# A change to a kernel

A Trainium2 kernel in raw Bass. Each change is traced through the code before it is run; then its result is given, and at the end why.

## The inputs

From the reference program:

~~~python
kernel_name = 'mk_adaln_d2_jaxref_r8_fe24c0'
~~~

The reference program's inputs, by name, type and shape:

~~~text
L0_attn_x: float32 [4, 1024, 128]
L0_attn_W_attn: float32 [128, 384]
L0_attn_b_attn: float32 [384]
L0_attn_W_proj: float32 [128, 128]
L0_attn_b_proj: float32 [128]
L0_ffn_gate_w: float32 [8, 128]
L0_ffn_experts_gate_up: float32 [8, 352, 128]
L0_ffn_experts_down: float32 [8, 128, 176]
L0_ffn_shared_gate_w: float32 [352, 128]
L0_ffn_shared_up_w: float32 [352, 128]
L0_ffn_shared_down_w: float32 [128, 352]
L0_ffn_shared_expert_gate_w: float32 [1, 128]
L0_c: float32 [4, 128]
L0_wmod: float32 [128, 768]
L1_attn_in_W: float32 [128, 128]
L1_attn_in_b: float32 [128]
L1_attn_log_dt: float32 [128]
L1_attn_C: float32 [128, 32, 2]
L1_attn_log_A_real: float32 [128, 32]
L1_attn_A_imag: float32 [128, 32]
L1_attn_D_skip: float32 [128]
L1_attn_glu_W: float32 [256, 128]
L1_attn_glu_b: float32 [256]
L1_attn_out_W: float32 [128, 128]
L1_attn_out_b: float32 [128]
L1_ffn_Wg: float32 [8, 128]
L1_ffn_W1: float32 [8, 352, 128]
L1_ffn_W2: float32 [8, 352, 128]
L1_ffn_W3: float32 [8, 128, 352]
L1_c: float32 [4, 128]
L1_wmod: float32 [128, 768]
~~~

## The kernel

This version passes the check below. Parts that the changes do not touch are left out, as marked.

~~~python
from contextlib import ExitStack
import numpy as np
import concourse.bass as bass
from concourse import mybir
F32 = mybir.dt.float32
BF16 = mybir.dt.bfloat16
U32 = mybir.dt.uint32
ALU = mybir.AluOpType
ACT = mybir.ActivationFunctionType
AX = mybir.AxisListType
P = 128
NB, T, C = 4, 1024, 128
TOK = NB * T
NT = TOK // P
TPB = T // P
ST = 512
NH, HD = 16, 8
HQ = 4
# ... lines 19 to 25 left out
def wait_before(eng, reg, sem, value, met):
    if isinstance(value, int):
        eng.wait_ge(sem, value)
        return
    eng.reg_mov(reg, value)
    eng.wait_ge(met, 1)
    eng.wait_ge(sem, reg)
def semaphore_of(nc, phase, name):
    s = phase.enter_context(nc.semaphore(name))
    phase.callback(nc.sync.sem_clear, s)
    return s
def after(eng, sem, n):
    if not (isinstance(n, int) and n <= 0):
        eng.wait_ge(sem, n)
def staged(eng, count, *stages, unroll=2):
    deep = max(delay for delay, f in stages)
    first = 1 + deep // unroll
    def tick(i, u):
        for delay, f in stages:
            j, v = i + (u - delay) // unroll, (u - delay) % unroll
            if not (isinstance(j, int) and not 0 <= unroll * j + v < count):
                f(j, v)
    for t in range(unroll * first):
        tick(t // unroll, t % unroll)
    with eng.Fori(first, count // unroll) as i:
        for u in range(unroll):
# ... lines 52 to 57 stand in the diff
    def __init__(self, eng, sem, base=0):
        self.eng, self.sem, self.base, self.n = eng, sem, base, 0
    def __call__(self, ins):
        self.n += 1
        ins.then_inc(self.sem, 1)
        self.eng.wait_ge(self.sem, self.base + self.n)
# ... lines 64 to 67 left out
        ins = v.bn_stats(st[:, u, :], x[:, u, :])
# ... lines 69 to 76 left out
def setup_phase(nc, w, d):
    with ExitStack() as ctx:
        sb = lambda n, s, t=F32: ctx.enter_context(nc.sbuf_tensor(n, s, t))
        ps = lambda n, s, t=F32: ctx.enter_context(nc.psum_tensor(n, s, t))
        sem = lambda n: semaphore_of(nc, ctx, n)
# ... lines 82 to 90 left out
        c_in, x_in, attn_in, cst_in = sem("c_in"), sem("x_in"), sem("attn_in"), sem("cst_in")
# ... lines 92 to 96 left out
        with nc.Block() as block:
            @block.sync
            def _(sp):
# ... lines 100 to 106 left out
                sp.dma_start(w.ident[:], d.ident).then_inc(attn_in, 16)
                sp.dma_start(w.bv[:], d.b_attn[2 * C:].rearrange("(o c) -> o c", o=1).to_broadcast([P, C])).then_inc(cst_in, 16)
                sp.dma_start(w.bo[:], d.b_proj.rearrange("(o c) -> o c", o=1).to_broadcast([P, C])).then_inc(cst_in, 16)
                sp.dma_start(w.wo[:], d.w_proj).then_inc(cst_in, 16)
# ... lines 111 to 122 stand in the diff
                pool.wait_ge(zero_set, 1)
                pool.iota(w.empty[:, :, C:C + 1].bitcast(U32), pattern=[[1, NSLOT], [0, 1]], base=2 * TOK,
                          channel_multiplier=NSLOT).then_inc(zero_set, 1)
            @block.scalar
            def _(act):
                act.wait_ge(c_in, 64)
                nc.scalar.activation(csS[:], csT[:], ACT.Silu).then_inc(silu_done, 1)
                act.wait_ge(vst, 8)
                nc.scalar.activation(w.t1[:], w.t1[:], ACT.Sqrt).then_inc(root_done, 1)
# ... lines 132 to 197 left out
def qkv_phase(nc, w, d):
    with ExitStack() as ctx:
        sb = lambda n, s, t=F32: ctx.enter_context(nc.sbuf_tensor(n, s, t))
        ps = lambda n, s, t=F32: ctx.enter_context(nc.psum_tensor(n, s, t))
        sem = lambda n: semaphore_of(nc, ctx, n)
# ... lines 203 to 252 left out
            def _(pool):
                def sin(b, u):
                    pool.wait_ge(qk_out, 4 * (2 * b + u) + 4)
                    sinb = w.rope[:, 1:2, u * ST:(u + 1) * ST].to_broadcast([P, 2, ST])
                    nc.gpsimd.tensor_tensor(raw[u][:, 2:4, :], raw[u][:, 2:4, :], sinb, ALU.mult).then_inc(sin_done, 1)
                staged(pool, NS, (0, sin))
# ... lines 259 to 295 left out
                def transpose(b, u):
                    s = 2 * b + u
                    pe.wait_ge(norm_done, s + 1)
                    after(pe, h_done, s - 1)
                    for j in range(4):
                        ins = nc.tensor.transpose(pT[:, u, j * C:(j + 1) * C], xn[u][:, j, :], w.ident[:])
                    ins.then_inc(tr_done, 1)
# ... lines 303 to 326 left out
SITEMS = ([(0, [0, 1, 2, 3], 128), (1, [0, 1, 2, 3], 256), (2, [0, 1], 512), (2, [2, 3], 512), (3, [0, 1], 512), (3, [2, 3], 512)]
# ... lines 328 to 344 left out
def attention_phase(nc, w, d):
    with ExitStack() as ctx:
        sb = lambda n, s, t=F32: ctx.enter_context(nc.sbuf_tensor(n, s, t))
        ps = lambda n, s, t=F32: ctx.enter_context(nc.psum_tensor(n, s, t))
        sem = lambda n: semaphore_of(nc, ctx, n)
# ... lines 350 to 387 left out
        with nc.Block() as block:
# ... lines 389 to 588 left out
            def _(dve):
# ... lines 590 to 607 left out
                def max_item(n, p):
                    src = ready()
# ... lines 610 to 613 left out
                def o_item(t, half):
                    src = ready()[:, 0:ST].rearrange("p (x h e) -> p x h e", x=4, h=HQ)
                    nc.vector.reciprocal(rec[half][:], src[:, :, :, HD]).then_inc(rec_done, 1)
                    dve.wait_ge(rec_done, 2 * t + half + 1)
                    dst = (w.y[:, t] if isinstance(t, int) else w.y[:, bass.ds(t, 1)][:, 0])[:, half * 4:half * 4 + 4, :]
# ... lines 619 to 642 left out
def project_phase(nc, w, d):
    with ExitStack() as ctx:
        sb = lambda n, s, t=F32: ctx.enter_context(nc.sbuf_tensor(n, s, t))
        ps = lambda n, s, t=F32: ctx.enter_context(nc.psum_tensor(n, s, t))
        sem = lambda n: semaphore_of(nc, ctx, n)
# ... lines 648 to 653 left out
        with nc.Block() as block:
            @block.scalar
            def _(act):
                def rows(b, u):
# ... lines 658 to 665 left out
                def transpose(b, u):
                    s = 2 * b + u
                    pe.wait_ge(y_in, s + 1)
                    after(pe, y_T, s - 1)
                    for j in range(4):
                        ins = nc.tensor.transpose(pT[:, u, j * C:(j + 1) * C], ys[u][:, j, :], w.ident[:])
                    ins.then_inc(y_tr, 1)
# ... lines 673 to 681 left out
            def _(dve):
# ... lines 683 to 687 left out
                def residual(b, u):
# ... lines 689 to 693 left out
                    g4 = w.gate[:, 0, bass.ds(b, 1), :].to_broadcast([P, 4, C])
                    link(nc.vector.tensor_tensor(o[u][:], o[u][:], g4, ALU.mult))
# ... lines 696 to 709 stand in the diff
            def _(act):
                act.wait_ge(st_step, 8)
# ... lines 712 to 814 stand in the diff
    with ExitStack() as ctx:
        sb = lambda n, s, t=F32: ctx.enter_context(nc.sbuf_tensor(f"{n}_{layer}", s, t))
        sem = lambda n: semaphore_of(nc, ctx, f"{n}_{layer}")
# ... lines 818 to 822 left out
        with ExitStack() as banks:
            ps = lambda n, s, t=F32: banks.enter_context(nc.psum_tensor(f"{n}_{layer}", s, t))
# ... lines 825 to 827 left out
            with nc.Block() as block:
                @block.vector
                def _(dve):
                    def rows(b, u):
# ... lines 832 to 848 left out
                def _(pool):
                    def keep(b, u):
                        pool.wait_ge(h_done, 2 * b + u + 1)
                        nc.gpsimd.tensor_copy(w.h[:, bass.ds(b * TPB + u * 4, 4), 0:C], hs[u][:]).then_inc(h_kept, 1)
                    nc.gpsimd.iota(w.h[:, :, C:C + 1].bitcast(U32), pattern=[[P, NT], [0, 1]], base=0, channel_multiplier=1)
                    staged(pool, 2 * NB, (0, keep))
# ... lines 855 to 894 left out
        nt = sb("nt", [P, NE])
        off = sb("off", [P, NE])
# ... lines 897 to 905 stand in the diff
            pg = ps("pg", [P, 2, 2, ST])
# ... lines 907 to 913 stand in the diff
        with nc.Block() as block:
            @block.vector
            def _(dve):
# ... lines 917 to 951 left out
                link(v.tensor_reduce(nt[:], bsum[:].rearrange("p (e t) -> p e t", e=NE), AX.X, ALU.add))
                link(v.tensor_scalar(nt[:], nt[:], 63.5, 1.0 / P, ALU.add, ALU.mult))
                link(v.tensor_scalar(nt[:], nt[:], 12582912.0, 12582912.0, ALU.add, ALU.subtract))
# ... lines 955 to 962 stand in the diff
                link(v.tensor_tensor(excl[:], excl[:], pp[:, 0, 0:NE * NT].rearrange("p (e t) -> p e t", e=NE), ALU.add))
# ... lines 964 to 967 left out
                dve.sem_inc(slots_done, 1)
                def product(i, u):
                    n = turn(i, u)
                    cw = cols[u % M]
                    dve.wait_ge(s_done, n + 1)
                    after(dve, d_ps, n - 1)
                    v.tensor_tensor(hid[u % 2][0:cw, :], sg[u % 2][0:cw, :], pg[0:cw, u % 2, 1, :], ALU.mult).then_inc(hid_done, 1)
# ... lines 975 to 977 left out
            def _(act):
                def silu(i, u):
                    n = turn(i, u)
                    cw = cols[u % M]
                    act.wait_ge(g_ps, n + 1)
                    after(act, hid_done, n - 1)
# ... lines 984 to 996 stand in the diff
                def up(i, u):
                    n, m = turn(i, u), u % M
# ... lines 999 to 1002 left out
                    ins.then_inc(g_ps, 1)
                def down(i, u):
                    n, m, h = turn(i, u), u % M, u // M
                    pe.wait_ge(hid_done, n + 1)
                    if m == 0:
                        after(pe, sh_out, 2 * i + h - 1)
                    for j in range(4):
                        ins = nc.tensor.matmul(pd[:, h, j * C:(j + 1) * C], hid[u % 2][0:cols[m], j * P:(j + 1) * P],
                                               w.shd[0:cols[m], m, :], start=m == 0 and j == 0, stop=m == M - 1, skip_group_check=True)
                    ins.then_inc(d_ps, 1)
# ... lines 1013 to 1029 stand in the diff
                pool.wait_ge(scattered[1], 16 * NT)
def experts_phase(nc, w, d, layer):
    I = (176, 352)[layer]
    cols = chunks_of(I)
    M = len(cols)
    with ExitStack() as ctx:
# ... lines 1036 to 1045 stand in the diff
        pg = ps("epg", [P, 2, 2, ST])
        ph = ps("eph", [P, 2, ST])
        pd = ps("epd", [P, ST])
# ... lines 1049 to 1055 stand in the diff
        def rows_of(a, n):
            v = a.rearrange("(i p) c -> i p c", p=P)
            return v[n] if const(n) else v[bass.ds(n, 1)][0]
        def loop(eng, step):
            for u in range(UN):
                step(u, u)
# ... lines 1062 to 1079 stand in the diff
                def step(n, u):
                    if not (const(n) and n < UN):
                        sp.wait_ge(y_out[u], (16 // UN) * (n - u))
                    sp.dma_start(xt[u][:], rows_of(d.xg[layer], n)).then_inc(x_in[u], 16)
                loop(sp, step)
            @block.gpsimd
            def _(pool):
                count = pool.alloc_register(f"y_count_{layer}")
                def step(n, u):
                    wait_before(pool, count, y_done, n + 1, in_ps)
                    nc.gpsimd.indirect_dma_start(out=d.yk, out_offset=bass.IndirectOffsetOnAxis(ap=xt[u][:, C:C + 1].bitcast(U32), axis=0),
                                                 in_=yo[u][:], in_offset=None).then_inc(y_out[u], 16)
# ... lines 1092 to 1095 left out
            def _(act):
                def x_copy(n, u):
                    act.wait_ge(in_ps, n + 1)
                    nc.scalar.copy(xT[u][:], pT[:, 0:P]).then_inc(in_T, 1)
                def silu(n, u):
                    act.wait_ge(up_ps, n + 1)
                    nc.scalar.activation(sg[u % 2][:], g_of(u % 2), ACT.Silu).then_inc(s_done, 1)
                def y_copy(n, u):
# ... lines 1104 to 1119 stand in the diff
                        ins = nc.vector.tensor_copy(hidT[u % 2][0:88, :, :], ph[0:88, u % 2, 0:M * P].rearrange("p (m c) -> p m c", m=M))
                    else:
                        nc.vector.tensor_copy(hidT[u % 2][:, 0:2, :], ph[:, u % 2, 0:2 * P].rearrange("p (m c) -> p m c", m=2))
# ... lines 1123 to 1129 stand in the diff
                    if const(n):
                        pe.wait_ge(x_in[u], 16 * (n // UN + 1))
                    else:
                        pe.wait_ge(x_in[u], (16 // UN) * (n - u) + 16)
# ... lines 1134 to 1140 stand in the diff
                    for k in range(2):
                        rhs = wt[:, 0, k * I:(k + 1) * I] if layer == 0 else wt[:, k, :]
# ... lines 1143 to 1145 left out
                def t_hid(n, u):
                    pe.wait_ge(hid_done, n + 1)
# ... lines 1148 to 1168 stand in the diff
        sem = lambda n: semaphore_of(nc, ctx, f"{n}_{layer}")
# ... lines 1170 to 1176 stand in the diff
                for s in range(2 * NB):
                    u = s % 4
                    if s >= 4:
                        act.wait_ge(x_done, s - 3)
                    for k in range(2):
                        at = k * TOK + s * ST
                        act.dma_start(gat[k][u][:], d.yk[at:at + ST, :].rearrange("(j p) c -> p j c", p=P)).then_inc(got[u], 16)
            @block.vector
            def _(dve):
                v = nc.vector
                for s in range(2 * NB):
# ... lines 1188 to 1202 stand in the diff
            @block.sync
            def _(sp):
                if layer == 1:
                    xo = d.out.rearrange("b (n p) c -> p (b n) c", p=P)
                    for s in range(2 * NB):
                        sp.wait_ge(x_done, s + 1)
                        sp.dma_start(xo[:, 4 * s:4 * s + 4, :], w.x[:, 4 * s:4 * s + 4, :]).then_inc(stored, 16)
                    sp.wait_ge(stored, 16 * 2 * NB)
NSTATE = 32
CG = P // NSTATE
NG = C // CG
LW = P + 1
GI = 4
# ... lines 1216 to 1244 left out
def s4_coefficients(nc, w, d, m):
# ... lines 1246 to 1248 left out
    with ExitStack() as ctx:
        sb = lambda n, s, t=F32: ctx.enter_context(nc.sbuf_tensor(n, s, t))
        ps = lambda n, s, t=F32: ctx.enter_context(nc.psum_tensor(n, s, t))
        sem = lambda n: semaphore_of(nc, ctx, n)
# ... lines 1253 to 1269 left out
        s_in, w_tr, w_out, c_step, e_done, z_done, co_out, rows_in, cols_ps, m_done, sin_done = (sem(n) for n in (
# ... lines 1271 to 1378 left out
def s4_input(nc, w, d, m):
    inT, inb, u_all, h_keep = (m[k] for k in ("inT", "inb", "u_all", "h_keep"))
    with ExitStack() as ctx:
        sb = lambda n, s, t=F32: ctx.enter_context(nc.sbuf_tensor(n, s, t))
        ps = lambda n, s, t=F32: ctx.enter_context(nc.psum_tensor(n, s, t))
        sem = lambda n: semaphore_of(nc, ctx, n)
# ... lines 1385 to 1412 left out
            def _(pool):
                def keep(b, u):
                    pool.wait_ge(h_done, 2 * b + u + 1)
                    nc.gpsimd.tensor_copy(h_keep[:, bass.ds(b * TPB + u * 4, 4), :], hs[u][:]).then_inc(h_kept, 1)
                staged(pool, 2 * NB, (0, keep))
            @block.scalar
            def _(act):
                def transposed(b, u):
                    s = 2 * b + u
                    act.wait_ge(tr_done, s + 1)
                    after(act, u_ps, s - 1)
                    nc.scalar.copy(hT[u][:], pT[:, u, :]).then_inc(hT_done, 1)
                staged(act, 2 * NB, (0, transposed))
            @block.tensor
            def _(pe):
                def transpose(b, u):
                    s = 2 * b + u
                    pe.wait_ge(h_done, s + 1)
                    after(pe, hT_done, s - 1)
                    for j in range(4):
                        ins = nc.tensor.matmul(pT[:, u, j * C:(j + 1) * C], hs[u][:, j, :], w.flip[:], start=True, stop=True)
                    ins.then_inc(tr_done, 1)
# ... lines 1435 to 1447 left out
        sb = lambda n, s, t=F32: ctx.enter_context(nc.sbuf_tensor(n, s, t))
        ps = lambda n, s, t=F32: ctx.enter_context(nc.psum_tensor(n, s, t))
        sem = lambda n: semaphore_of(nc, ctx, n)
# ... lines 1451 to 1458 left out
        w_in = [sem(f"sw_in{u}") for u in range(2)]
# ... lines 1460 to 1550 left out
def s4_output(nc, w, d, m):
    powr, h_c, u_all, y_all = (m[k] for k in ("powr", "h_c", "u_all", "y_all"))
    NI = NG // GI
    CI = GI * CG
    with ExitStack() as ctx:
        sb = lambda n, s, t=F32: ctx.enter_context(nc.sbuf_tensor(n, s, t))
        ps = lambda n, s, t=F32: ctx.enter_context(nc.psum_tensor(n, s, t))
        sem = lambda n: semaphore_of(nc, ctx, n)
# ... lines 1559 to 1561 left out
        py = ps("py", [P, 2, ST])
        w_in = [sem(f"yw_in{u}") for u in range(2)]
        z_set, hd_done, y_ps, y_out = sem("z_set"), sem("hd_done"), sem("y_ps"), sem("y_out4")
        with nc.Block() as block:
            @block.sync
            def _(sp):
                def load(i, u):
                    n = 2 * i + u
                    after(sp, y_ps, n - 1)
                    sp.dma_start(wr[u][:], powr[:, :, bass.ds(n * GI, GI), :]).then_inc(w_in[u], 16)
                    src = bass.AP(d.kpad.tensor, n * (CI * 2 * P) + 1, [[1, P], [2 * P, CI], [1, P]])
                    sp.dma_start(tz[u][:], src).then_inc(w_in[u], 16)
                staged(sp, NI, (0, load))
# ... lines 1575 to 1607 left out
            def _(act):
                count = act.alloc_register("gelu_count")
                def gelu(i, u):
                    n = 2 * i + u
                    wait_before(act, count, y_ps, n + 1, hd_done)
                    dst = y_all[:].rearrange("p t c -> p c t")[:, bass.ds(n * CI, CI), :]
                    nc.scalar.activation(dst, py[:, u, :].rearrange("p (c t) -> p c t", c=CI), ACT.Gelu).then_inc(y_out, 1)
                staged(act, NI, (0, gelu))
def s4_gate(nc, w, d, m):
    gluT, glub, outT, outb, y_all, h_keep = (m[k] for k in ("gluT", "glub", "outT", "outb", "y_all", "h_keep"))
    with ExitStack() as ctx:
        sb = lambda n, s, t=F32: ctx.enter_context(nc.sbuf_tensor(n, s, t))
        ps = lambda n, s, t=F32: ctx.enter_context(nc.psum_tensor(n, s, t))
        sem = lambda n: semaphore_of(nc, ctx, n)
# ... lines 1622 to 1631 left out
        with nc.Block() as block:
            @block.gpsimd
            def _(pool):
                def rows(b, u):
                    after(pool, y_tr, 2 * b + u - 1)
                    nc.gpsimd.tensor_copy(ys[u][:], y_all[:, bass.ds(b * TPB + u * 4, 4), :]).then_inc(y_in, 1)
                staged(pool, 2 * NB, (0, rows))
            @block.tensor
            def _(pe):
                def transpose(b, u):
                    s = 2 * b + u
                    pe.wait_ge(y_in, s + 1)
                    after(pe, y_T, s - 1)
                    for j in range(4):
                        ins = nc.tensor.transpose(pT[:, u, j * C:(j + 1) * C], ys[u][:, j, :], w.ident[:])
                    ins.then_inc(y_tr, 1)
# ... lines 1648 to 1663 left out
            def _(act):
                def sigmoid(b, u):
                    s = 2 * b + u
                    act.wait_ge(z_ps, s + 1)
                    after(act, y2_done, s - 1)
                    nc.scalar.activation(sig[u][:], pz[:, 2 * u + 1, :], ACT.Sigmoid, bias=glub[:, 1:2]).then_inc(sg_done, 1)
                staged(act, 2 * NB, (0, sigmoid))
            @block.vector
            def _(dve):
# ... lines 1673 to 1684 left out
                def residual(b, u):
# ... lines 1686 to 1692 left out
                    xs = w.x[:, bass.ds(b * TPB + u * 4, 4), :]
                    v.tensor_tensor(xs, xs, o[u][:], ALU.add).then_inc(x_done, 1)
# ... lines 1695 to 1701 stand in the diff
    w = Work()
    with ExitStack() as ctx:
        sb = lambda n, shape, t=F32: ctx.enter_context(nc.sbuf_tensor(n, shape, t))
        w.x = sb("x", [P, NT, C])
        w.y = sb("y", [P, NQUAD, TPB, 32])
# ... lines 1707 to 1713 stand in the diff
        w.gate, w.modr = sb("gate", [P, 4, NB, C]), sb("modr", [P, 4, NB, C])
# ... lines 1715 to 1734 stand in the diff
                s4_phase(nc, w, d)
            with ExitStack() as own:
# ... lines 1737 to 1748 stand in the diff
_INPUTS = {
    "x": "L0_attn_x", "w_attn": "L0_attn_W_attn", "b_attn": "L0_attn_b_attn", "w_proj": "L0_attn_W_proj", "b_proj": "L0_attn_b_proj",
# ... lines 1751 to 1757 left out
def _constants():
    bf16 = mybir.dt.np(BF16)
    at = np.arange(P)
# ... lines 1761 to 1763 left out
    return {
        "rope": np.stack([np.cos(angle), np.sin(angle)], 1).astype(np.float32),
        "ident": np.eye(P, dtype=np.float32),
        "flip": np.ascontiguousarray(np.eye(P, dtype=np.float32)[::-1]),
        "identb": np.eye(P).astype(bf16),
# ... lines 1769 to 1774 stand in the diff
    from types import SimpleNamespace
    import concourse.bacc as bacc
# ... lines 1777 to 1790 left out
~~~

## The check

Each version is built for the chip and then run in the instruction-level simulator with its race detector on. The run must end, and the outputs must be finite and agree with the reference within bounds. A version can fail by a data race, a semaphore race, a deadlock, NaN or inf, wrong values, a read of memory that it has not written, or a refusal by the build. The simulator fills memory that was never written with NaN and refuses most reads of bytes that still belong to an earlier tile. The race detector takes semaphore waits and drains, with what follows from them, as order. Queue order serves between TensorE's matmuls and transposes, except in the row-tile case below; on another engine it does not order a compute instruction's write after an earlier compute instruction's read, whatever the distance. It also counts as data races, when nothing orders them, two engines on one PSUM bank and 32-partition quadrant, reads included; two matmuls from different row tiles of one tiling mode into one bank and quadrant; and two Pool instructions in which different Q7 cores both read or both write the same 16 partitions, the cores being counted from each operand's start partition. A wait on an engine's compute instruction covers its earlier compute instructions. Most reads of SBUF or PSUM bytes last written under another tensor's name are refused, padding included.

## Change 1, to the kernel above

~~~diff
--- before.py
+++ after.py
@@ -52,6 +52,10 @@
             tick(i, u)
     for t in range(count, count + deep):
         tick(t // unroll, t % unroll)
+def borrowed(nc, phase, semaphores):
+    for s in semaphores:
+        phase.callback(nc.sync.sem_clear, s)
+    return semaphores
 class Work:
     pass
 class Chain:
@@ -111,12 +115,12 @@
                 sp.dma_start(w.rope[:], d.rope).then_inc(cst_in, 16)
                 sp.dma_start(w.identb[:], d.identb).then_inc(cst_in, 16)
                 sp.dma_start(w.maskb[:], d.maskb).then_inc(cst_in, 16)
-                for src, dst in ((d.trib, w.trib), (d.onesb, w.onesb), (d.iota, w.iota), (d.flip, w.flip)):
+                for src, dst in ((d.trib, w.trib), (d.onesb, w.onesb), (d.iota, w.iota), (d.flip, w.flip), (d.octal, w.octal)):
                     sp.dma_start(dst[:], src).then_inc(cst_in, 16)
                 sp.wait_ge(zero_set, 2)
                 for layer in range(2):
                     sp.dma_start(d.xg[layer].rearrange("(p n) c -> p n c", p=P), w.empty[:]).then_inc(w.empty_out, 16)
-                sp.wait_ge(cst_in, 16 * 10)
+                sp.wait_ge(cst_in, 16 * 11)
             @block.gpsimd
             def _(pool):
                 pool.memset(w.empty[:], 0.0).then_inc(zero_set, 1)
@@ -696,14 +700,33 @@
                     xs = w.x[:, bass.ds(b * TPB + u * 4, 4), :]
                     nc.vector.tensor_tensor(xs, xs, o[u][:], ALU.add).then_inc(x_done, 1)
                 staged(dve, 2 * NB, (0, transposed), (1, residual))
-def stats_phase(nc, w, name):
+def stats_phase(nc, w, name, d=None, layer=None):
     with ExitStack() as ctx:
-        st_step, root = semaphore_of(nc, ctx, f"st_step{name}"), semaphore_of(nc, ctx, f"root{name}")
+        sem = lambda n: semaphore_of(nc, ctx, n + name)
+        st_step, root, r_in, r_tr = sem("st_step"), sem("root"), sem("r_in"), sem("r_tr")
+        if layer is not None:
+            rows = ctx.enter_context(nc.sbuf_tensor(f"router_rows{layer}", [NE + 1, C], F32))
+            rt_ps = ctx.enter_context(nc.psum_tensor(f"router_ps{layer}", [P, NE + 1], F32))
+            NR = NE + 1 - layer
         with nc.Block() as block:
+            @block.sync
+            def _(sp):
+                if layer is not None:
+                    sp.dma_start(rows[0:NE, :], (d.gate_w, d.wg)[layer]).then_inc(r_in, 16)
+                    if layer == 0:
+                        sp.dma_start(rows[NE:NE + 1, :], d.seg).then_inc(r_in, 16)
+            @block.tensor
+            def _(pe):
+                if layer is not None:
+                    pe.wait_ge(r_in, 16 * (2 - layer))
+                    nc.tensor.transpose(rt_ps[:, 0:NR], rows[0:NR, :], w.ident[0:NR, 0:NR]).then_inc(r_tr, 1)
             @block.vector
             def _(dve):
                 link = Chain(dve, st_step)
                 link(layernorm_stats(nc, dve, link, w.x, w))
+                if layer is not None:
+                    dve.wait_ge(r_tr, 1)
+                    nc.vector.tensor_copy(w.rt[:], rt_ps[:, 0:NR])
                 dve.wait_ge(root, 1)
                 nc.vector.reciprocal(w.rstd[:], w.t1[:])
             @block.scalar
@@ -712,103 +735,85 @@
                 nc.scalar.activation(w.t1[:], w.t1[:], ACT.Sqrt).then_inc(root, 1)
 NE = 8
 SI = 352
+XW = C + 2
 NSLOT = 2 * NT + NE
 UN = 8
+LAG = 2
 def chunks_of(width):
     return {176: [88, 88], 352: [128, 128, 96]}[width]
-def weights_phase(nc, w, d, layer):
+def weights_parts(nc, w, d, layer, ctx, up_banks, down_banks):
     I = (176, 352)[layer]
     NK = layer + 1
-    with ExitStack() as ctx:
-        sb = lambda n, s, t=F32: ctx.enter_context(nc.sbuf_tensor(f"{n}_w{layer}", s, t))
-        ps = lambda n, s, t=F32: ctx.enter_context(nc.psum_tensor(f"{n}_w{layer}", s, t))
-        sem = lambda n: semaphore_of(nc, ctx, f"{n}_w{layer}")
-        R = 88
-        rows = [sb(f"rows{u}", [R, 3, 4, C]) for u in range(2)]
-        dn = [sb(f"dn{u}", [P, 352]) for u in range(2)]
-        gp = ps("gp", [P, 3, ST])
-        dp = ps("dp", [P, ST])
-        w_in = [sem(f"w_in{u}") for u in range(2)]
-        w_tr, w_out = sem("w_tr"), sem("w_out")
-        const = lambda e: isinstance(e, int)
-        ups, down = ((d.gu0,), d.dn0) if layer == 0 else ((d.w1, d.w2), d.w3)
-        at = lambda a, e: a[:, e] if const(e) else a[:, bass.ds(e, 1)][:, 0]
-        def turns(eng, turn, last):
-            turn(0, 0)
-            turn(1, 1)
-            with eng.Fori(1, NE // 2) as i:
-                for u in range(2):
-                    turn(2 * i + u, u)
-            last()
-        with nc.Block() as block:
-            @block.sync
-            def _(sp):
-                def turn(e, u):
-                    if not (const(e) and e < 2):
-                        sp.wait_ge(w_tr, e - 1)
-                    pick = lambda a: a[e] if const(e) else a[bass.ds(e, 1)][0]
-                    for k, src in enumerate(ups):
-                        sp.dma_start(rows[u][:, k], pick(src).rearrange("(n p) c -> p n c", p=R)).then_inc(w_in[u], 16)
-                    sp.dma_start(dn[u][:, 0:I], pick(down)).then_inc(w_in[u], 16)
-                def last():
-                    sp.wait_ge(w_tr, NE - 1)
-                    sp.dma_start(rows[0][0:NE, 2, 0, :], (d.gate_w, d.wg)[layer]).then_inc(w_in[0], 16)
-                    if layer == 0:
-                        for k, src in enumerate((d.sg, d.su)):
-                            sp.dma_start(rows[0][:, k], src.rearrange("(n p) c -> p n c", p=R)).then_inc(w_in[0], 16)
-                        sp.dma_start(rows[0][0:1, 2, 1, :], d.seg).then_inc(w_in[0], 16)
-                        sp.dma_start(dn[0][:], d.sd).then_inc(w_in[0], 16)
-                turns(sp, turn, last)
-            @block.tensor
-            def _(pe):
-                def up_tr(u, k):
-                    for m in range(4):
-                        ins = nc.tensor.transpose(gp[:, k, m * R:(m + 1) * R], rows[u][:, k, m, :], w.ident[0:R, 0:R])
-                    return ins
-                def down_tr(u, width):
-                    c0 = 0
-                    for m, cw in enumerate(chunks_of(width)):
-                        ins = nc.tensor.transpose(dp[0:cw, m * C:(m + 1) * C], dn[u][:, c0:c0 + cw], w.ident[:])
-                        c0 += cw
-                    return ins
-                def turn(e, u):
-                    n = 16 * (NK + 1)
-                    pe.wait_ge(w_in[u], n * (e // 2 + 1) if const(e) else (e - u) * (n // 2) + n)
-                    pe.wait_ge(w_out, e)
-                    for k in range(NK):
-                        up_tr(u, k)
-                    down_tr(u, I).then_inc(w_tr, 1)
-                def last():
-                    pe.wait_ge(w_in[0], 16 * (NK + 1) * (NE // 2) + 16 * (5 if layer == 0 else 1))
-                    pe.wait_ge(w_out, NE)
-                    ins = nc.tensor.transpose(gp[:, 2, 0:NE], rows[0][0:NE, 2, 0, :], w.ident[0:NE, 0:NE])
-                    if layer == 0:
-                        nc.tensor.transpose(gp[:, 2, NE:NE + 1], rows[0][0:1, 2, 1, :], w.ident[0:1, 0:1])
-                        up_tr(0, 0)
-                        up_tr(0, 1)
-                        ins = down_tr(0, SI)
-                    ins.then_inc(w_tr, 1)
-                turns(pe, turn, last)
-            @block.vector
-            def _(dve):
-                def down_out(dst, width):
-                    cs = chunks_of(width)
-                    full = [m for m, cw in enumerate(cs) if cw == cs[0]]
-                    ins = nc.vector.tensor_copy(dst[0:cs[0], 0:len(full), :], dp[0:cs[0], 0:len(full) * C].rearrange("p (m c) -> p m c", c=C))
-                    if len(full) < len(cs):
-                        ins = nc.vector.tensor_copy(dst[0:cs[-1], len(full), :], dp[0:cs[-1], len(full) * C:len(cs) * C])
-                    return ins
-                def turn(e, u):
-                    dve.wait_ge(w_tr, e + 1)
-                    nc.vector.tensor_copy(at(w.up, e), gp[:, 0:NK, 0:352])
-                    down_out(at(w.down, e), I).then_inc(w_out, 1)
-                def last():
-                    dve.wait_ge(w_tr, NE + 1)
-                    nc.vector.tensor_copy(w.rt[:], gp[:, 2, 0:w.rt.shape[1]])
-                    if layer == 0:
-                        nc.vector.tensor_copy(w.shgu[:], gp[:, 0:2, 0:352])
-                        down_out(w.shd, SI)
-                turns(dve, turn, last)
+    R = 88
+    WB = 4
+    sb = lambda n, s, t=F32: ctx.enter_context(nc.sbuf_tensor(f"{n}_w{layer}", s, t))
+    sem = lambda n: semaphore_of(nc, ctx, f"{n}_w{layer}")
+    rows = [sb(f"rows{u}", [R, 2, 4, C]) for u in range(WB)]
+    dn = [sb(f"dn{u}", [P, 352]) for u in range(WB)]
+    w_in = [sem(f"w_in{u}") for u in range(WB)]
+    w_tr, w_out = sem("w_tr"), sem("w_out")
+    ups, down = ((d.gu0,), d.dn0) if layer == 0 else ((d.w1, d.w2), d.w3)
+    at = lambda a, e: a[:, e] if isinstance(e, int) else a[:, bass.ds(e, 1)][:, 0]
+    def loads(sp):
+        def load(i, u):
+            e = WB * i + u
+            after(sp, w_tr, e - WB + 1)
+            pick = lambda a: a[e] if isinstance(e, int) else a[bass.ds(e, 1)][0]
+            for k, src in enumerate(ups):
+                sp.dma_start(rows[u][:, k], pick(src).rearrange("(n p) c -> p n c", p=R)).then_inc(w_in[u], 16)
+            sp.dma_start(dn[u][:, 0:I], pick(down)).then_inc(w_in[u], 16)
+        staged(sp, NE, (0, load), unroll=WB)
+        if layer == 0:
+            sp.wait_ge(w_tr, NE - WB + 1)
+            for k, src in enumerate((d.sg, d.su)):
+                sp.dma_start(rows[0][:, k], src.rearrange("(n p) c -> p n c", p=R)).then_inc(w_in[0], 16)
+            sp.dma_start(dn[0][:], d.sd).then_inc(w_in[0], 16)
+    def transposes(pe):
+        def up_tr(bank, u, k):
+            for m in range(4):
+                ins = nc.tensor.transpose(bank[:, m * R:(m + 1) * R], rows[u][:, k, m, :], w.ident[0:R, 0:R])
+            return ins
+        def down_tr(bank, u, width):
+            c0 = 0
+            for m, cw in enumerate(chunks_of(width)):
+                ins = nc.tensor.transpose(bank[0:cw, m * C:(m + 1) * C], dn[u][:, c0:c0 + cw], w.ident[:])
+                c0 += cw
+            return ins
+        def turn(i, u):
+            pe.wait_ge(w_in[u], 16 * (NK + 1) * (i + 1))
+            after(pe, w_out, WB * i + u - 1)
+            for k in range(NK):
+                up_tr(up_banks[u % 2][k], u, k)
+            down_tr(down_banks[u % 2], u, I).then_inc(w_tr, 1)
+        staged(pe, NE, (0, turn), unroll=WB)
+        if layer == 0:
+            pe.wait_ge(w_in[0], 16 * (NK + 1) * (NE // WB) + 16 * 3)
+            pe.wait_ge(w_out, NE)
+            for k in range(2):
+                up_tr((up_banks[0] + up_banks[1])[k], 0, k)
+            down_tr(down_banks[0], 0, SI).then_inc(w_tr, 1)
+            pe.wait_ge(w_out, NE + 1)
+    def copies(act):
+        def down_out(dst, bank, width):
+            cs = chunks_of(width)
+            full = [m for m, cw in enumerate(cs) if cw == cs[0]]
+            ins = nc.scalar.copy(dst[0:cs[0], 0:len(full), :], bank[0:cs[0], 0:len(full) * C].rearrange("p (m c) -> p m c", c=C))
+            if len(full) < len(cs):
+                ins = nc.scalar.copy(dst[0:cs[-1], len(full), :], bank[0:cs[-1], len(full) * C:len(cs) * C])
+            return ins
+        def turn(i, u):
+            e = WB * i + u
+            act.wait_ge(w_tr, e + 1)
+            for k in range(NK):
+                nc.scalar.copy(at(w.up, e)[:, k, :], up_banks[u % 2][k][:, 0:352])
+            down_out(at(w.down, e), down_banks[u % 2], I).then_inc(w_out, 1)
+        staged(act, NE, (0, turn), unroll=WB)
+        if layer == 0:
+            act.wait_ge(w_tr, NE + 1)
+            for k in range(2):
+                nc.scalar.copy(w.shgu[:, k, :], (up_banks[0] + up_banks[1])[k][:, 0:352])
+            down_out(w.shd, down_banks[0], SI).then_inc(w_out, 1)
+    return loads, transposes, copies
 def route_phase(nc, w, d, layer):
     NR = NE + 1 if layer == 0 else NE
     cols = chunks_of(SI)
@@ -897,9 +902,10 @@
         tmp = sb("tmp", [P, NE, NT])
         slf = sb("slf", [P, NT])
         ge = sb("ge", [P, NSLOT, NE])
-        te = sb("te", [P, NSLOT])
+        te = sb("te", [P, NSLOT + UN])
+        word = sb("word", [P, NSLOT // UN + 1])
         ps = lambda n, s, t=F32: ctx.enter_context(nc.psum_tensor(f"{n}_{layer}", s, t))
-        pp = ps("pp", [P, 2, ST])
+        pp = ps("pp", [P, 2, NE * NT])
         if layer == 0:
             sg = [sb(f"sg{u}", [P, ST]) for u in range(2)]
             hid = [sb(f"hid{u}", [P, ST]) for u in range(2)]
@@ -907,7 +913,13 @@
             pd = ps("pd", [P, 2, ST])
         g_ps, s_done, hid_done, d_ps, sh_out = sem("g_ps"), sem("s_done"), sem("hid_done"), sem("d_ps"), sem("sh_out")
         q_step, ex_done, both_done, pre_ps = sem("q_step"), sem("ex_done"), sem("both_done"), sem("pre_ps")
-        slots_done, scattered, second = sem("slots_done"), [sem(f"scattered{k}") for k in range(2)], sem("second")
+        slots_done, scattered, second = sem("slots_done"), borrowed(nc, ctx, w.scattered), sem("second")
+        if layer == 0:
+            up_banks, down_banks = [[pg[:, 0, 0]], [pg[:, 0, 1]]], [pg[:, 1, 0], pg[:, 1, 1]]
+        else:
+            gp, dp = ps("gp", [P, 4, ST]), ps("dp", [P, 2, ST])
+            up_banks, down_banks = [[gp[:, 2 * u + k] for k in range(2)] for u in range(2)], [dp[:, u] for u in range(2)]
+        load_weights, transpose_weights, copy_weights = weights_parts(nc, w, d, layer, ctx, up_banks, down_banks)
         M = len(cols)
         NC = 2 * NB * M
         turn = lambda i, u: 2 * M * i + u
@@ -955,8 +967,13 @@
                 link(v.tensor_tensor_scan(out=off[:], data0=ones[:, 0:NE], data1=nt[:], initial=0.0, op0=ALU.mult, op1=ALU.add))
                 link(v.tensor_tensor(ge[:], w.iota[:, 0:NSLOT].rearrange("p (i o) -> p i o", o=1).to_broadcast([P, NSLOT, NE]),
                                      off[:].rearrange("p (o e) -> p o e", o=1).to_broadcast([P, NSLOT, NE]), ALU.is_ge))
-                link(v.tensor_reduce(te[:], ge[:], AX.X, ALU.add))
-                link(v.tensor_scalar(w.tile_expert[:], te[:], float(NE - 1), None, ALU.min))
+                link(v.memset(te[:], 0.0))
+                link(v.tensor_reduce(te[:, LAG:LAG + NSLOT], ge[:], AX.X, ALU.add))
+                link(v.tensor_scalar(te[:, LAG:LAG + NSLOT], te[:, LAG:LAG + NSLOT], float(NE - 1), None, ALU.min))
+                digits = te[:].rearrange("p (g j) -> p g j", j=UN)
+                link(v.tensor_tensor(digits, digits, w.octal[:].rearrange("p (o j) -> p o j", o=1).to_broadcast([P, NSLOT // UN + 1, UN]), ALU.mult))
+                link(v.tensor_reduce(word[:], digits, AX.X, ALU.add))
+                link(v.tensor_copy(w.tile_expert[:], word[:]))
                 link(v.tensor_tensor(off[:], off[:], nt[:], ALU.subtract))
                 link(v.scalar_tensor_tensor(out=off[:], in0=off[:], scalar=float(P), in1=base[:], op0=ALU.mult, op1=ALU.subtract))
                 link(v.tensor_tensor(excl[:], excl[:], off[:].rearrange("p (e o) -> p e o", o=1).to_broadcast([P, NE, NT]), ALU.add))
@@ -984,13 +1001,19 @@
                     nc.scalar.activation(sg[u % 2][0:cw, :], pg[0:cw, u % 2, 0, :], ACT.Silu).then_inc(s_done, 1)
                 def out(i, u):
                     if u % M == M - 1:
-                        act.wait_ge(d_ps, turn(i, u) + 1)
-                        nc.scalar.copy(w.sh[:, bass.ds(i * TPB + u // M * 4, 4), :],
-                                       pd[:, u // M, :].rearrange("p (j c) -> p j c", j=4)).then_inc(sh_out, 1)
+                        wait_before(act, count, d_ps, turn(i, u) + 1, g_ps)
+                        for j in range(4):
+                            t = i * TPB + u // M * 4 + j
+                            ins = nc.scalar.activation(w.sh[:, bass.ds(t, 1), :].rearrange("p o c -> p (o c)"), pd[:, u // M, j * C:(j + 1) * C],
+                                                       ACT.Copy, scale=w.shw[:, bass.ds(t, 1)])
+                        ins.then_inc(sh_out, 1)
+                count = act.alloc_register(f"shared_count_{layer}")
                 if layer == 0:
                     act.wait_ge(q_step, 2)
                     nc.scalar.activation(sc[:], sc[:], ACT.Exp).then_inc(ex_done, 1)
                     nc.scalar.activation(w.shw[:], lg[:, :, NE], ACT.Exp, scale=-1.0).then_inc(ex_done, 1)
+                copy_weights(act)
+                if layer == 0:
                     staged(act, NC, (0, silu), (2, out), unroll=2 * M)
             @block.tensor
             def _(pe):
@@ -1013,17 +1036,25 @@
                 pe.wait_ge(both_done, 1)
                 nc.tensor.matmul(pp[:, 0, 0:NE * NT], w.trib[:], both[:].rearrange("p e t -> p (e t)"), start=True, stop=True)
                 nc.tensor.matmul(pp[:, 1, 0:NE * NT], w.onesb[:], both[:].rearrange("p e t -> p (e t)"), start=True, stop=True).then_inc(pre_ps, 1)
+                transpose_weights(pe)
                 if layer == 0:
                     staged(pe, NC, (0, up), (1, down), unroll=2 * M)
+            @block.sync
+            def _(sp):
+                load_weights(sp)
             @block.gpsimd
             def _(pool):
                 pool.wait_ge(slots_done, 1)
+                weight = w.h[:, :, C + 1:C + 2].rearrange("p t o -> p (t o)")
+                nc.gpsimd.tensor_copy(weight, w.wt[0][:]).then_inc(second, 1)
+                pool.wait_ge(second, 1)
                 for k in range(2):
                     if k == 1:
                         pool.wait_ge(scattered[0], 16 * NT)
                         index = w.h[:, :, C:C + 1].bitcast(U32)
+                        nc.gpsimd.tensor_copy(weight, w.wt[1][:])
                         nc.gpsimd.iota(index, pattern=[[P, NT], [0, 1]], base=TOK, channel_multiplier=1).then_inc(second, 1)
-                        pool.wait_ge(second, 1)
+                        pool.wait_ge(second, 2)
                     for t in range(NT):
                         nc.gpsimd.indirect_dma_start(out=d.xg[layer], out_offset=bass.IndirectOffsetOnAxis(ap=w.slot[k][:, t:t + 1], axis=0),
                                                      in_=w.h[:, t, :], in_offset=None).then_inc(scattered[k], 16)
@@ -1036,10 +1067,10 @@
         sb = lambda n, s, t=F32: ctx.enter_context(nc.sbuf_tensor(f"{n}_{layer}", s, t))
         ps = lambda n, s, t=F32: ctx.enter_context(nc.psum_tensor(f"{n}_{layer}", s, t))
         sem = lambda n: semaphore_of(nc, ctx, f"{n}_{layer}")
-        xt = [sb(f"xt{u}", [P, C + 1]) for u in range(UN)]
+        xt = [sb(f"xt{u}", [P, XW]) for u in range(UN)]
         xT = [sb(f"xT{u}", [P, P]) for u in range(UN)]
         sg = [sb(f"esg{u}", [P, I]) for u in range(2)]
-        hid = [sb(f"ehid{u}", [P, I]) for u in range(2)]
+        hid = [sb(f"ehid{u}", [P, I]) for u in range(4)]
         hidT = [sb(f"ehidT{u}", [P, M, P]) for u in range(2)]
         yo = [sb(f"yo{u}", [P, C]) for u in range(UN)]
         pT = ps("epT", [P, ST])
@@ -1049,7 +1080,7 @@
         g_of = lambda u: pg[:, u, 0, 0:I]
         u_of = lambda u: pg[:, u, 1, 0:I]
         x_in = [sem(f"xin{u}") for u in range(UN)]
-        y_out = [sem(f"yout{u}") for u in range(UN)]
+        y_out = borrowed(nc, ctx, w.y_out)
         in_ps, in_T, up_ps, s_done, hid_done, hid_ps, hid_T, dn_ps, y_done = (
             sem("in_ps"), sem("in_T"), sem("up_ps"), sem("s_done"), sem("ehid_done"), sem("hid_ps"), sem("hid_T"), sem("dn_ps"), sem("y_done"))
         const = lambda n: isinstance(n, int)
@@ -1062,18 +1093,22 @@
             with eng.Fori(1, NSLOT // UN) as i:
                 for u in range(UN):
                     step(UN * i + u, u)
-        def skewed(eng, *stages):
-            def step(n, u):
+        def skewed(eng, *stages, begin=lambda i: None, tick=lambda u: None):
+            def step(n, u, at):
+                tick(at)
                 for k, f in stages:
                     if not (const(n) and not 0 <= n + k < NSLOT):
                         f(n + k, (u + k) % UN)
+            begin(0)
             for n in range(UN):
-                step(n, n)
+                step(n, n, n)
             with eng.Fori(1, NSLOT // UN - 1) as i:
+                begin(i)
                 for u in range(UN):
-                    step(UN * i + u, u)
-            for n in range(NSLOT - UN, NSLOT + 1):
-                step(n, n % UN)
+                    step(UN * i + u, u, u)
+            begin(NSLOT // UN - 1)
+            for u in range(UN + LAG):
+                step(NSLOT - UN + u, u % UN, u)
         with nc.Block() as block:
             @block.sync
             def _(sp):
@@ -1104,16 +1139,16 @@
                     act.wait_ge(dn_ps, n + 1)
                     if not (const(n) and n < UN):
                         act.wait_ge(y_out[u], (16 // UN) * (n - u))
-                    nc.scalar.copy(yo[u][:], pd[:, 0:C]).then_inc(y_done, 1)
+                    nc.scalar.activation(yo[u][:], pd[:, 0:C], ACT.Copy, scale=xt[u][:, C + 1:C + 2]).then_inc(y_done, 1)
                 x_copy(0, 0)
                 x_copy(1, 1)
                 silu(0, 0)
-                skewed(act, (2, x_copy), (1, silu), (-1, y_copy))
+                skewed(act, (2, x_copy), (1, silu), (-LAG, y_copy))
             @block.vector
             def _(dve):
                 def product(n, u):
                     dve.wait_ge(s_done, n + 1)
-                    nc.vector.tensor_tensor(hid[u % 2][:], sg[u % 2][:], u_of(u % 2), ALU.mult).then_inc(hid_done, 1)
+                    nc.vector.tensor_tensor(hid[u % 4][:], sg[u % 2][:], u_of(u % 2), ALU.mult).then_inc(hid_done, 1)
                 def hid_copy(n, u):
                     dve.wait_ge(hid_ps, n + 1)
                     if I == 176:
@@ -1123,7 +1158,7 @@
                         ins = nc.vector.tensor_copy(hidT[u % 2][0:96, 2, :], ph[0:96, u % 2, 2 * P:3 * P])
                     ins.then_inc(hid_T, 1)
                 product(0, 0)
-                skewed(dve, (1, product), (0, hid_copy))
+                skewed(dve, (1, product), (-1, hid_copy))
             @block.tensor
             def _(pe):
                 def t_in(n, u):
@@ -1134,7 +1169,7 @@
                     after(pe, in_T, n)
                     nc.tensor.transpose(pT[:, 0:P], xt[u][:, 0:C], w.ident[:]).then_inc(in_ps, 1)
                 def up(n, u):
-                    e = pe.value_load(w.tile_expert[0:1, n:n + 1] if const(n) else w.tile_expert[0:1, bass.ds(n, 1)], min_val=0, max_val=NE - 1)
+                    e = expert(1)
                     pe.wait_ge(in_T, n + 1)
                     after(pe, hid_done, n - 1)
                     wt = w.up[:, bass.ds(e, 1)][:, 0]
@@ -1148,21 +1183,33 @@
                     after(pe, hid_T, n - 1)
                     c0 = 0
                     for m, cw in enumerate(cols):
-                        ins = nc.tensor.transpose(ph[0:cw, u % 2, m * P:(m + 1) * P], hid[u % 2][:, c0:c0 + cw], w.ident[:])
+                        ins = nc.tensor.transpose(ph[0:cw, u % 2, m * P:(m + 1) * P], hid[u % 4][:, c0:c0 + cw], w.ident[:])
                         c0 += cw
                     ins.then_inc(hid_ps, 1)
                 def down(n, u):
-                    e = pe.value_load(w.tile_expert[0:1, n:n + 1] if const(n) else w.tile_expert[0:1, bass.ds(n, 1)], min_val=0, max_val=NE - 1)
+                    e = expert(-LAG)
                     pe.wait_ge(hid_T, n + 1)
                     after(pe, y_done, n)
                     wt = w.down[:, bass.ds(e, 1)][:, 0]
                     for m, cw in enumerate(cols):
                         ins = nc.tensor.matmul(pd[:, 0:C], hidT[u % 2][0:cw, m, :], wt[0:cw, m, :], start=m == 0, stop=m == M - 1)
                     ins.then_inc(dn_ps, 1)
+                place, words = [0], [None, None]
+                def begin(i):
+                    for k in range(2):
+                        at = w.tile_expert[0:1, i + k:i + k + 1] if const(i) else w.tile_expert[0:1, bass.ds(i + k, 1)]
+                        words[k] = pe.value_load(at, min_val=0, max_val=8 ** UN - 1)
+                def tick(u):
+                    place[0] = u
+                def expert(k):
+                    at = place[0] + LAG + k
+                    return (words[at // UN] >> (3 * (at % UN))) & (NE - 1)
                 t_in(0, 0)
                 t_in(1, 1)
+                begin(0)
+                tick(-1)
                 up(0, 0)
-                skewed(pe, (2, t_in), (1, up), (0, t_hid), (-1, down))
+                skewed(pe, (2, t_in), (1, up), (-1, t_hid), (-LAG, down), begin=begin, tick=tick)
 def combine_phase(nc, w, d, layer):
     with ExitStack() as ctx:
         sb = lambda n, s, t=F32: ctx.enter_context(nc.sbuf_tensor(f"{n}_{layer}", s, t))
@@ -1170,7 +1217,7 @@
         gat = [[sb(f"gat{k}_{u}", [P, 4, C]) for u in range(4)] for k in range(2)]
         got = [sem(f"got{u}") for u in range(4)]
         c_step, x_done, stored = sem("c_step"), sem("x_done"), sem("stored")
-        NSTEP = 6 if layer == 0 else 4
+        NSTEP = 4 if layer == 0 else 3
         with nc.Block() as block:
             @block.scalar
             def _(act):
@@ -1188,15 +1235,10 @@
                     u, b = s % 4, s // 2
                     dve.wait_ge(got[u], 16 * 2 * (s // 4 + 1))
                     link = Chain(dve, c_step, NSTEP * s)
-                    tw = lambda a: a[:, 4 * s:4 * s + 4].rearrange("p (j o) -> p j o", o=1).to_broadcast([P, 4, C])
                     a0, a1 = gat[0][u][:], gat[1][u][:]
-                    v.tensor_tensor(a0, a0, tw(w.wt[0][:]), ALU.mult)
-                    link(v.tensor_tensor(a1, a1, tw(w.wt[1][:]), ALU.mult))
                     link(v.tensor_tensor(a0, a0, a1, ALU.add))
                     if layer == 0:
-                        sh = w.sh[:, 4 * s:4 * s + 4, :]
-                        link(v.tensor_tensor(a1, sh, tw(w.shw[:]), ALU.mult))
-                        link(v.tensor_tensor(a0, a0, a1, ALU.add))
+                        link(v.tensor_tensor(a0, a0, w.sh[:, 4 * s:4 * s + 4, :], ALU.add))
                     link(v.tensor_tensor(a0, a0, w.gate[:, 2 * layer + 1, b:b + 1, :].to_broadcast([P, 4, C]), ALU.mult))
                     link(v.tensor_tensor(w.x[:, 4 * s:4 * s + 4, :], w.x[:, 4 * s:4 * s + 4, :], a0, ALU.add))
                     dve.sem_inc(x_done, 1)
@@ -1695,7 +1737,7 @@
                 staged(dve, 2 * NB, (0, transposed), (1, gated), (2, residual))
 def program(nc, d):
     d.qk = nc.dram_tensor("qk", [2, NB, 3, C, T], BF16, kind="Internal").ap()
-    d.xg = [nc.dram_tensor(f"xg{layer}", [NSLOT * P, C + 1], F32, kind="Internal").ap() for layer in range(2)]
+    d.xg = [nc.dram_tensor(f"xg{layer}", [NSLOT * P, XW], F32, kind="Internal").ap() for layer in range(2)]
     d.yk = nc.dram_tensor("yk", [2 * TOK + NSLOT * P, C], F32, kind="Internal").ap()
     d.coef = nc.dram_tensor("coef", [6, C * NSTATE], F32, kind="Internal").ap()
     d.kpad = nc.dram_tensor("kpad", [C, 2 * P], F32, kind="Internal").ap()
@@ -1707,7 +1749,7 @@
         w.v = sb("v", [P, NQUAD, TPB, 32])
         w.ident, w.flip = sb("ident", [P, P]), sb("flip", [P, P])
         w.identb, w.trib, w.onesb = (sb(n, [P, P], BF16) for n in ("identb", "trib", "onesb"))
-        w.iota = sb("iota", [P, P + 1])
+        w.iota, w.octal = sb("iota", [P, P + 1]), sb("octal", [P, UN])
         w.bnst = sb("bnst", [P, NT, 6])
         w.mean, w.rstd, w.t0, w.t1 = (sb(n, [P, NT]) for n in ("mean", "rstd", "t0", "t1"))
         w.mod = sb("mod", [P, 2, 6, NB])
@@ -1715,20 +1757,22 @@
         w.moda = sb("moda", [P, 2, NB, C])
         w.wo, w.bo = sb("wo", [P, C]), sb("bo", [P, C])
         w.maskb = sb("maskb", [P, P], BF16)
+        w.scattered = [ctx.enter_context(nc.semaphore(f"scattered{k}")) for k in range(2)]
+        w.y_out = [ctx.enter_context(nc.semaphore(f"tile_out{u}")) for u in range(UN)]
         w.sh = w.y[:].rearrange("p a b c -> p (a b c)").rearrange("p (t c) -> p t c", c=C)
         with ExitStack() as first:
             sf = lambda n, shape, t=F32: first.enter_context(nc.sbuf_tensor(n, shape, t))
             w.wqkv, w.wqk = sf("wqkv", [P, 3 * C]), sf("wqk", [P, 4, C])
             w.bqk, w.bv = sf("bqk", [P, 4]), sf("bv", [P, C])
             w.rope = sf("rope", [P, 2, T])
-            w.empty, w.empty_out = sf("empty", [P, NSLOT, C + 1]), semaphore_of(nc, first, "empty_out")
+            w.empty, w.empty_out = sf("empty", [P, NSLOT, XW]), semaphore_of(nc, first, "empty_out")
             setup_phase(nc, w, d)
             qkv_phase(nc, w, d)
         attention_phase(nc, w, d)
         project_phase(nc, w, d)
         w.wt, w.slot = [sb(f"wt{k}", [P, NT]) for k in range(2)], [sb(f"slot{k}", [P, NT], U32) for k in range(2)]
         w.shw = sb("shw", [P, NT])
-        w.tile_expert = sb("tile_expert", [P, NSLOT], mybir.dt.int32)
+        w.tile_expert = sb("tile_expert", [P, NSLOT // UN + 1], mybir.dt.int32)
         for layer in range(2):
             if layer == 1:
                 stats_phase(nc, w, "c")
@@ -1737,12 +1781,11 @@
                 so = lambda n, shape: own.enter_context(nc.sbuf_tensor(f"{n}{layer}", shape, F32))
                 w.up = so("up", [P, NE, layer + 1, 352])
                 w.down = so("down", [P, NE, (2, 3)[layer], C])
-                w.h = so("h", [P, NT, C + 1])
+                w.h = so("h", [P, NT, XW])
                 w.rt = so("rt", [P, (NE + 1, NE)[layer]])
                 if layer == 0:
                     w.shgu, w.shd = so("shgu", [P, 2, SI]), so("shd", [P, 3, C])
-                weights_phase(nc, w, d, layer)
-                stats_phase(nc, w, "bd"[layer])
+                stats_phase(nc, w, "bd"[layer], d, layer)
                 route_phase(nc, w, d, layer)
                 experts_phase(nc, w, d, layer)
                 combine_phase(nc, w, d, layer)
@@ -1769,6 +1812,7 @@
         "maskb": np.where(at[None, :] > at[:, None], NEG, 0).astype(bf16),
         "trib": (at[:, None] < at[None, :]).astype(bf16),
         "onesb": np.ones((P, P), bf16),
+        "octal": np.tile(8.0 ** np.arange(UN, dtype=np.float32), (P, 1)).astype(np.float32),
         "iota": np.tile(np.arange(P + 1, dtype=np.float32), (P, 1)),
     }
 def kernel(**inputs):
~~~

### Trace

1. The hunks, in order.
   - `borrowed` registers clears for semaphores that it does not own.
   - Setup loads `w.octal`; the `cst_in` target goes to 16·11.
   - `stats_phase` loads and transposes the router rows into `w.rt`.
   - `weights_phase` becomes `weights_parts` (four row slots, two bank sets, copies on ACT) and runs inside the second route block.
   - Route: `te` is [P,80], `word` [P,10], `pp` one bank; octal packing; scaled shared copy; weight column C+1 in `w.h`.
   - Experts: `xt` is XW wide, `hid` has four buffers, stages `(-1, t_hid)` and `(-LAG, down)`, packed expert words.
   - Combine has fewer links; `xg` and `empty` grow to XW; `scattered` and `y_out` are owned by `program`.

2. Setup count. `cst_in` receives rope, identb, maskb, the five of the loop, bv, bo and wo, which makes 11. The target matches. `"octal"` is added to `_constants`; how constants reach `d` is in omitted lines.

3. `stats_phase`. Layer 0 sends two DMAs to `r_in`, and PE waits 16·2. Layer 1 sends one, and PE waits 16. The transpose reads `rows[0:9]` or `rows[0:8]`, exactly what was loaded. DVE waits `r_tr` before copying `rt_ps`. The copy is outside `link`, so does ACT's `st_step >= 8` shift? The `link(layernorm_stats(...))` sequence is unchanged, so it does not. `w.rt` has 9 or 8 columns, matching NR. The call with `"c"` leaves the added SP and PE functions empty.

4. PSUM in the route block. `pp` is 2·256·4 = 2048 B, one bank. Layer 0: 1 + 4 (`pg`) + 2 (`pd`) = 7 banks. Layer 1: 1 + 4 (`gp`) + 2 (`dp`) = 7. Two `start=True` matmuls now share `pp`'s bank. Does the second destroy the first? The Trainium skill's PSUM page says that such a start clears the written bits and leaves data it does not write; the first matmul is a complete group and nothing accumulates on it later. DVE reads both after `pre_ps`.

5. Weight loads. Slot u of e = 4i+u is reloaded after `w_tr >= e-3`, meaning expert e-4 is transposed: e=3 skips, e=4 waits 1, e=7 waits 4. The shared load waits `w_tr >= 5`, so e=4 has left slot 0. Each `w_in[u]` gains 32 per load in layer 0 and 48 in layer 1; PE waits `16*(NK+1)*(i+1)`, the full total. The shared wait is 16·2·2+48 = 112; the slot receives 64+48 = 112.

6. Weight banks. PE at e waits `w_out >= e-1`, so the copy of e-2 from the same set is complete. In layer 0, set 0 is `pg[:,0,0]`, `pg[:,1,0]`, and set 1 is `pg[:,0,1]`, `pg[:,1,1]`; ACT reading one set never meets PE writing the other. The shared part uses banks of both sets after `w_out >= 8`, and the final `pe.wait_ge(w_out, NE + 1)` precedes `up`, which overwrites `pg` and reads `shgu`. ACT performs its exps before `copy_weights`, so DVE's routing chain is not held behind the weights. No cycle: PE's matmuls for `pre_ps` precede the transposes. Widths are 352 and at most 384 fp32, below 512.

7. Expert packing. 72+8 = 80 positions, ten groups of eight. Tile n is at position n+2; the memset supplies 0, 1 and 74..79. A word is at most 8^8-1 = 16777215, below 2^24, so every fp32 sum and the int32 copy are exact. All steps are linked.

8. Shared scaling. `out` reads `w.shw` on ACT, while its last value comes from DVE in omitted lines. The printed chain is `d_ps` from `down`, which waits `hid_done`, issued by DVE after `slots_done`; an earlier DVE write is covered. `sh_out` is on the fourth copy, covering the other three. The scale is a [P,1] SBUF operand, which the ScalarE page allows as a per-partition pointer.

9. Weight column. Pool waits `slots_done`, copies `wt[0]` with `second` = 1, waits 1, scatters. For k=1 it waits for `scattered[0]` at 16·NT, then copies and runs iota, which raises `second` to 2. Could the unincremented copy still be running? The wait on iota covers earlier Pool work, and each core handles the same partitions in both. All columns of `w.h[:, t, :]` are written: 0:C by `keep`, C by iota, C+1 by the copy. The merge `"p t o -> p (t o)"` has a size-1 inner dimension and is one strided run; the builder's handling of it is not printed. Padding rows get weight 0 from `empty`.

10. `skewed` bounds. The static part is n=0..7, the loop covers 8..63, the tail 64..73. Down runs from tile 0 at n=2 to tile 71 at n=73. `t_hid` and `hid_copy` finish tile 71 at n=72. At i=1, u=0, `y_copy` takes tile 6 with u=6 and waits 2·0 = 0, correct since slot 6 is fresh.

11. Word indexing. `up` uses at = u+3 and `down` uses at = u, relative to group i. Prologue: place -1 gives at 2, tile 0. At i=1, u=7, up is tile 16: at 10 selects word 2, digit 2, position 18. Tail: `begin(8)` loads words 8 and 9 of ten; u=9 gives word 9, digit 1, position 73, tile 71. Masking bounds e to 7.

12. Buffer reuse under the longer lag.
   - `hid`: product(m) follows hid_copy(m-3) on DVE, which waited `hid_ps >= m-2`; t_hid(m-4) is done, and four buffers suffice.
   - `hidT`: hid_copy(k) waits for t_hid(k) at PE step k+1, after down(k-2) at step k. Covered.
   - `ph`: `hid_T >= n-1` gives hid_copy(n-2).
   - `pg`: `hid_done >= n-1` gives product(n-2).
   - `pd`: `y_done >= n`.
   - `xt`: y_copy's scale read precedes `y_done`, the scatter, `y_out`, and then SP's reload.

13. Deadlock at a middle step n. PE's down(n-2) needs hid_copy(n-2) at DVE step n-1, after product(n), which needs silu(n) at ACT step n-1, which needs up(n) at PE step n-1. `y_done >= n-2` needs y_copy(n-3) at ACT step n-1, fed by down(n-3) at PE step n-1. Every dependence points to an earlier PE step.

14. Combine and semaphores. Layer 0 has links a0+a1, sh, gate, x: four. Layer 1 has three. Both equal NSTEP. `scattered` is waited to its full total before the phase's clear; the final `y_out` waits are in omitted lines.

15. Space. The four row slots and `dn` add 4·4096+4·1408 = 22016 B to the route phase; its total cannot be formed. `empty` grows by 288 B.

16. Forecast: a pass is likely. The riskiest new access is the reuse of `hidT` under `(-1, hid_copy)` with `(-LAG, down)`, closed by `dve.wait_ge(hid_ps, n + 1)`. Residual risk lies in builder acceptance of the shifted word expressions and the merged weight view.

Verdict before the run: it passes the check (chance of passing: 79 in 100).

### Result

The version failed with a semaphore race.

~~~text
SemaphoreRace: Pool (I-10371) drains, which waits for semaphore $100 scattered0 to reach 1024, the software DGE's count for the DMAs it queued on it, but the semaphore is at 512 after being decremented or cleared without a dma_reset: on hardware Pool is still waiting (dma_reset the semaphore before clearing it).
~~~

## Trying a fix

The message says that Pool's drain expects `scattered0` at 1024 while it holds 512. The change set this off with `borrowed(nc, ctx, w.scattered)`: `program` allocates one pair for both layers, and `borrowed` only registers `nc.sync.sem_clear`. In layer 0, NT = 32 scatters add 16 each, which is 512. The clear returns the semaphore to 0, but the software DGE's count stays. Layer 1 adds 512 to each, giving 512 against 1024. `scattered[1]` has the same fault, and each `y_out[u]` would reach 144 against 288. With the waits' targets left as they are, a repair must keep value and count equal, yet let both layers' waits start at 0. Semaphores of their own per layer, held by `program` and cleared at its end, do both. Running totals over the layers would also alter the likely final `y_out` waits, which are not printed.

~~~diff
--- before.py
+++ after.py
@@ -53,8 +53,4 @@
     for t in range(count, count + deep):
         tick(t // unroll, t % unroll)
-def borrowed(nc, phase, semaphores):
-    for s in semaphores:
-        phase.callback(nc.sync.sem_clear, s)
-    return semaphores
 class Work:
     pass
@@ -914,5 +910,5 @@
         g_ps, s_done, hid_done, d_ps, sh_out = sem("g_ps"), sem("s_done"), sem("hid_done"), sem("d_ps"), sem("sh_out")
         q_step, ex_done, both_done, pre_ps = sem("q_step"), sem("ex_done"), sem("both_done"), sem("pre_ps")
-        slots_done, scattered, second = sem("slots_done"), borrowed(nc, ctx, w.scattered), sem("second")
+        slots_done, scattered, second = sem("slots_done"), w.scattered[layer], sem("second")
         if layer == 0:
             up_banks, down_banks = [[pg[:, 0, 0]], [pg[:, 0, 1]]], [pg[:, 1, 0], pg[:, 1, 1]]
@@ -1081,5 +1077,5 @@
         u_of = lambda u: pg[:, u, 1, 0:I]
         x_in = [sem(f"xin{u}") for u in range(UN)]
-        y_out = borrowed(nc, ctx, w.y_out)
+        y_out = w.y_out[layer]
         in_ps, in_T, up_ps, s_done, hid_done, hid_ps, hid_T, dn_ps, y_done = (
             sem("in_ps"), sem("in_T"), sem("up_ps"), sem("s_done"), sem("ehid_done"), sem("hid_ps"), sem("hid_T"), sem("dn_ps"), sem("y_done"))
@@ -1758,6 +1754,6 @@
         w.wo, w.bo = sb("wo", [P, C]), sb("bo", [P, C])
         w.maskb = sb("maskb", [P, P], BF16)
-        w.scattered = [ctx.enter_context(nc.semaphore(f"scattered{k}")) for k in range(2)]
-        w.y_out = [ctx.enter_context(nc.semaphore(f"tile_out{u}")) for u in range(UN)]
+        w.scattered = [[semaphore_of(nc, ctx, f"scattered{k}_{layer}") for k in range(2)] for layer in range(2)]
+        w.y_out = [[semaphore_of(nc, ctx, f"tile_out{u}_{layer}") for u in range(UN)] for layer in range(2)]
         w.sh = w.y[:].rearrange("p a b c -> p (a b c)").rearrange("p (t c) -> p t c", c=C)
         with ExitStack() as first:
~~~

Each scatter semaphore now receives 512 once and each `y_out[u]` 144 once, with no clear before later Pool drains, so value and count agree. All printed waits keep their targets. The program holds 20 such semaphores instead of 10, so an omitted phase could run short of semaphores, which is unlikely. A larger risk is a fault in layer 1's experts, which the stop may have hidden. A pass is likely. Chance of passing: 85 in 100.

The patched version passed the check.

The run confirms the cause for `scattered`; it tested neither the `y_out` hunks alone nor the second `y_out` total, and the patched version was not run on a chip. The patch cures the fault and adds no wait. It gives up one set of semaphores for both layers, so 20 stand for 10. A `dma_reset` in `borrowed`, before its clear, was the other place. The remark on the final `y_out` waits rests on left-out lines.

## Why change 1 failed

The rule comes from the message, in its words `dma_reset the semaphore before clearing it`: a plain clear lowers the semaphore but not the software DGE's count. The kernel's own `16 * NT` waits are met in both layers, so only Pool's drain shows the difference.

Before the change, each route phase made its `scattered` pair, and each experts phase its `y_out` set, through its own `sem`. They too were cleared at phase end, but likely no later DMA was queued on the same semaphore object.

By the message, Pool would still be waiting on hardware.

The trace in hindsight. Step 14 stopped short: "`scattered` is waited to its full total before the phase's clear" tested only the order of wait and clear within one layer, and took a cleared semaphore to be as good as a new one. Step 1 had listed `borrowed` as registering clears for semaphores that it does not own, but no step carried that into the second layer. Step 16 then forecast a pass and placed the residual risk in the builder, which accepted the version.

Three printed places show the reuse: `w.scattered` is created outside `for layer in range(2)`, `borrowed(nc, ctx, w.scattered)` clears it in each route phase, and `indirect_dma_start` on Pool increments it in both. That the DGE keeps a count which a clear leaves alone is what the message adds.

The patched version still clears these semaphores with `sem_clear`, but only when `program` ends, after their last DMA.

The counts recomputed in steps 2, 4, 5, 10, 12 and 15 hold. The patched version passed, so no second fault showed.

To carry over. When Pool-issued DMAs raise one semaphore in several uses, check whether a decrement, or a clear without a `dma_reset` before it, falls between two of them, and compare the total queued over all uses with the value that the semaphore then reaches.
